# Two gated cross-attention layers with mixture-of-experts and structured feed-forward

A Trainium2 kernel in raw Bass, and a series of changes to it. Each change is traced through the code, then its result is given.

Sixteen sequences of 128 tokens are handled in four groups of four; the names of the semaphores follow a group from stage to stage. Layer 0's attention stacks keys and queries in `ks` and `qs`, scores them once on the PE for the row maxima, writes the negated maxima into a spare row of `qs`, and scores again transposed for the exponentials. The loop `mixture` then runs the experts of layer 0 for group g, with layer 1's attention for group g - 1 woven in at fixed steps such as `CP_AT`, and layer 1's feed-forward follows. Each of the five queues has its own program, and only semaphore counts order one queue against another; `Own` makes Pool and the vector queue wait for their own results.

## The inputs

The reference program's inputs, by name, type and shape:

~~~text
x: float32 [16, 128, 128]
ctx_1024: float32 [16, 120, 128]
g_xattn: float32 [2]
g_ffn: float32 [2]
L0_xattn_Wq: float32 [128, 128]
L0_xattn_bq: float32 [128]
L0_xattn_Wk: float32 [128, 128]
L0_xattn_bk: float32 [128]
L0_xattn_Wv: float32 [128, 128]
L0_xattn_bv: float32 [128]
L0_xattn_Wo: float32 [128, 128]
L0_xattn_bo: float32 [128]
L0_ffn_norm_scale: float32 [128]
L0_ffn_wg: float32 [128, 16]
L0_ffn_bg: float32 [16]
L0_ffn_w1: float32 [16, 128, 256]
L0_ffn_b1: float32 [16, 256]
L0_ffn_w2: float32 [16, 128, 128]
L0_ffn_b2: float32 [16, 128]
L1_xattn_Wq: float32 [128, 128]
L1_xattn_bq: float32 [128]
L1_xattn_Wk: float32 [128, 128]
L1_xattn_bk: float32 [128]
L1_xattn_Wv: float32 [128, 128]
L1_xattn_bv: float32 [128]
L1_ffn_W_exp: float32 [128, 512]
L1_ffn_b_exp: float32 [512]
L1_ffn_up_weights: float32 [9, 256, 2, 2]
L1_ffn_up_bias: float32 [512]
L1_ffn_down_weights: float32 [9, 256, 2, 2]
L1_ffn_W_con: float32 [512, 128]
L1_ffn_b_con: float32 [128]
L1_ffn_down_bias: float32 [128]
~~~

## The kernel

This version passes the check below. Parts that the changes do not touch are left out, as marked.

~~~python
from contextlib import ExitStack
import numpy as np
import concourse.bass as bass
from concourse import mybir
F32 = mybir.dt.float32
F32R = mybir.dt.float32r
ALU = mybir.AluOpType
ACT = mybir.ActivationFunctionType
AX = mybir.AxisListType
P = 128
GB = 4
LIMIT = 7.0
ALPHA = 1.702
EPS = 1e-5
GELU_LIMIT = float(LIMIT / (1.0 + np.exp(-ALPHA * LIMIT)))
class Own:
    def __init__(self, eng, sem):
        self.eng, self.sem, self.n, self.base = eng, sem, 0, 0
    def then_wait(self, ins):
        ins.then_inc(self.sem, 1)
        self.n += 1
        self.eng.wait_ge(self.sem, self.base + self.n)
    def mark(self, ins):
        ins.then_inc(self.sem, 1)
        self.n += 1
    def wait(self):
        self.eng.wait_ge(self.sem, self.base + self.n)
def flamingo_layers(nc, a, out):
    NT, NB, D = a["x"].shape
    M = a["ctx_1024"].shape[2]
    E = a["L0_ffn_wg"].shape[1]
    HD = 8
    H = D // HD
    HG = 4
    HR = H // HG
    G = NB // GB
    GT = GB * NT
    HID = a["L1_ffn_W_exp"].shape[1] * P
    HC = HID // P
    BLK = 16
    NBLK = P // BLK
    LOW, HIGH = HC * BLK, HC * NBLK
    NLOW, NHIGH = 4, 3
    assert 2 ** NLOW == BLK and 2 ** NHIGH == NBLK and HC == 4
    MAX_ROW, ZERO_ROW = 3, 7
    LAG, XT_AT, LG_AT, CX_AT, CQ_AT, CS_AT, EXP_AT, CP_AT, CV_AT, GT_AT = 3, 2, 3, 8, 9, 10, 11, 12, 13, 10
    NORM4 = 8
    HALF = NB // 2
    SCALE = HD ** -0.5
    assert NT == P and D == P and H == HG * HR
    with ExitStack() as ctx:
        def sb(name, shape, dt=F32):
            return ctx.enter_context(nc.sbuf_tensor(name, shape, dt))
        def sem(name):
            return ctx.enter_context(nc.semaphore(name))
# ... lines 56 to 62 left out
        w1_lo = sb("w1_lo", [P, E, 2, P], F32R)
        w2_sb = x_sb
        stats = sb("stats", [P, NB, 6])
        mean = sb("mean", [P, NB])
        rr = sb("rr", [P, 2, NB])
        rstd, rms = rr[:, 0, :], rr[:, 1, :]
        warm = sb("warm", [P, 2])
        rings = sb("rings", [P, 7, 2, GT])
        ident = sb("ident", [P, P])
        which = sb("which", [P, 32])
        NG = 4
        gates = sb("gates", [P, NG, GT])
        NW = 7
# ... lines 76 to 118 left out
        gate_rows = nc.dram_tensor("gate_rows", [2, E, GT], F32, kind="Internal").ap()
# ... lines 120 to 142 left out
        UP_L, UP_H, DN_L, DN_H, W_T, HALFWAY, TWO, ONE = range(8)
        def chunk(i, c):
            return mats[:, i, c * P:(c + 1) * P]
# ... lines 146 to 161 left out
        bank = [ctx.enter_context(nc.psum_tensor(f"bank{i}", [P, 512], F32)) for i in range(8)]
        SB, PK, PQ, TP, PO = bank[0:4], bank[4], bank[5], bank[6], bank[7]
        OF = (2, 3, 0, 1)
        def score_bank(b, n):
            return bank[(HG * b + n) % 3]
        def turned_bank(b, gg):
            return bank[3 + (HG * b + gg) % 3]
        names = """ld_x0 ld_x1 ld_x2 ld_x3 ld_wa ld_wb ld_kb ld_small ld_w2 ld_moe ld_exp ld_con ld_fly ctx_ld0 ctx_ld1 ctx_ld2 ctx_ld3 id_rdy consts qs_zero ks_fill
            tanh_rdy xr_rdy xn_rdy xn_turned bvb_rdy bo_mm v1_rdy xnt_rdy
            k0_mm kt_rdy k1_mm k1_rdy v_mm v_rdy q_mm qt_rdy ks_ld0 ks_ld1 qs_ld0 qs_ld1
            s_mm nt_rdy nt_turned mxr_rdy mx_ld0 mx_ld1 bo_rdy st_mm exp_rdy v_st pv_mm ot_rdy ot_turned on_rdy on_turned ont_rdy o_mm x1_rdy
            w1_split b1_rdy
            m_xn m_turned m_xnt m_xh m_xl m_lg_mm m_lgd m_exp m_gf m_g_turned gt_st m_gt m_ha m_hb m_gate0 m_gate1 m_gate2 m_gate3 m_sg m_eb m_eq
            m_ec m_s m_y m_ys m_ys_turned m_x2 c_xn c_turned c_xnt c_q c_qt c_s c_max c_exp c_p_turned c_pt c_pv c_x3
            ln2_var ln2_pow x1_st c_st c_rs x3_st d_rs m_xo m_cmp m_ties d_xn d_bias d_turned d_xnt d_h d_g d_o d_x4 d_out dve_own pool_own bw_ld0 bw_ld1
            sums_rdy up_mats up_mm1 up_ev1 up_mm2 up_ev2 ub_mm1 ub_ev1 ub_mm2 ub_rdy up_crossed up_turned wup_rdy
            dn_crossed dn_mm1 dn_ev1 dn_mm2 wd_rdy upb_rdy""".split()
        s = {n: sem(n) for n in names}
        CH = (SB[1], SB[3], PQ, SB[2], PO)
        def need(eng, name, value):
            if not isinstance(value, int) or value > 0:
                eng.wait_ge(s[name], value)
        def pipelined(eng, body):
            for g in range(G):
                body(g)
        def first(g):
            return isinstance(g, int) and g == 0
        def last(g):
            return isinstance(g, int) and g == G - 1
        def high(g):
            return xhl[:, :, :].rearrange("p s c -> p (s c)")[:, bass.ds((g % 2) * 2 * GT, GT)]
        def low(g):
            return xhl[:, :, :].rearrange("p s c -> p (s c)")[:, bass.ds((g % 2) * 2 * GT + GT, GT)]
        def stack_k(eng, g):
            eng.dma_start(ks[0:P:4, g % 2, :, :], kt_row[:, g, :]).then_inc(s[f"ks_ld{g % 2}"], 16)
        def stack_q(eng, g):
            eng.dma_start(qs[0:P:4, g % 2, :, :], q_rows[g]).then_inc(s[f"qs_ld{g % 2}"], 16)
        block = ctx.enter_context(nc.Block())
        @block.sync
        def _(sp):
            def rows_in(g):
                sp.dma_start(x_sb[:, g * GB:(g + 1) * GB, :],
                             a["x"][:, g * GB:(g + 1) * GB, :]).then_inc(s[f"ld_x{g}"], 16)
            sp.dma_start(wt[:, 0:4, :], a["weights"][:, 0:4, :]).then_inc(s["ld_wa"], 16)
            rows_in(0)
            sp.dma_start(wt[:, 4:NW, :], a["weights"][:, 4:NW, :]).then_inc(s["ld_wb"], 16)
            for g in range(1, G):
                rows_in(g)
            v = a["rows"]
            sp.dma_start(rows[:, :], bass.AP(tensor=v.tensor, offset=v.offset, ap=[[0, P], [1, v.shape[0]]])
                         ).then_inc(s["ld_small"], 16)
            sp.wait_ge(s["ks_fill"], 1)
            sp.wait_ge(s["kt_rdy"], 1)
            stack_k(sp, 0)
            sp.dma_start(flies, a["flies"]).then_inc(s["ld_fly"], 16)
            sp.wait_ge(s["qs_zero"], 1)
            sp.wait_ge(s["qt_rdy"], 1)
            stack_q(sp, 0)
            sp.wait_ge(s["ks_fill"], 2)
            sp.wait_ge(s["kt_rdy"], 2)
            stack_k(sp, 1)
            sp.dma_start(mats[:, W_T, :].rearrange("p (c d) -> p c d", c=HC), a["L1_ffn_W_exp"]).then_inc(s["ld_exp"], 16)
            sp.wait_ge(s["qs_zero"], 2)
            sp.wait_ge(s["qt_rdy"], 2)
            stack_q(sp, 1)
            sp.dma_start(wdn[:, :, :], a["L1_ffn_W_con"]).then_inc(s["ld_con"], 16)
            sp.dma_start(wg_sb[:, :], a["L0_ffn_wg"]).then_inc(s["ld_moe"], 16)
            sp.dma_start(b2_sb[:, :], a["L0_ffn_b2"]).then_inc(s["ld_moe"], 16)
            def stack_max(b):
                sp.wait_ge(s["mxr_rdy"], b + 1)
                sp.dma_start(qs[MAX_ROW:P:32, (b // GB) % 2, :, b % GB * P:(b % GB + 1) * P], mxr[:, b % 2, :]
                             ).then_inc(s[f"mx_ld{b % 2}"], 16)
            for b in range(NB):
                stack_max(b)
                g = b // GB + 1
                if b % GB == 0 and 2 <= g < G:
                    sp.wait_ge(s["kt_rdy"], g + 1)
                    sp.wait_ge(s["st_mm"], (g - 1) * GB * HG)
                    stack_k(sp, g)
                    sp.wait_ge(s["qt_rdy"], g + 1)
                    stack_q(sp, g)
                    sp.dma_start(qs[MAX_ROW:P:32, g % 2, :, :], qs[ZERO_ROW:P:32, g % 2, :, :]
                                 ).then_inc(s[f"qs_ld{g % 2}"], 16)
                if b in (10, 11):
                    sp.wait_ge(s["xr_rdy"], G)
                    part = slice((b - 10) * E // 2, (b - 9) * E // 2)
                    sp.dma_start(w2_sb[:, part, :], a["L0_ffn_w2"][:, part, :]).then_inc(s["ld_w2"], 16)
            for n in range(G * E):
                g, e = n // E, n % E
                sp.wait_ge(s["gt_st"], 16 * (g + 1))
                need(sp, "m_eq", n + 1 - NG)
                v = gate_rows[g % 2, e:e + 1, :]
                sp.dma_start(gates[:, n % NG, :], bass.AP(tensor=v.tensor, offset=v.offset, ap=[[0, P], [1, GT]])
                             ).then_inc(s[f"m_gate{n % NG}"], 16)
            for g in range(G + 1):
                seqs = slice(g * GB, (g + 1) * GB) if g < G - 1 else slice((g + G - 1) * 2, (g + G) * 2)
                sp.wait_ge(s["d_x4"], g + 1)
                sp.dma_start(out[:, seqs, :], xr[:, seqs, :]).then_inc(s["d_out"], 16)
            sp.wait_ge(s["d_out"], 16 * (G + 1))
        @block.gpsimd
        def _(pool):
# ... lines 263 to 265 left out
            pool.affine_select(out=ident[:, :], in_=ident[:, :], compare_op=ALU.not_equal, fill=1.0,
                               base=0, pattern=[[-1, P]], channel_multiplier=1).then_inc(s["id_rdy"], 1)
            pool.memset(qs[:, 0, :, :], 0.0).then_inc(s["qs_zero"], 1)
            NQ = E // 4
            def fetch(n):
                if n < NQ:
                    src = a["L0_ffn_w1"][:, 4 * n:4 * n + 4, :, :]
                    dst = bw[:, n % 2, :].rearrange("p (e t c) -> p e t c", e=4, t=2)
                    pool.dma_start(dst, src).then_inc(s[f"bw_ld{n % 2}"], 16)
            def fetched(n):
                pool.wait_ge(s[f"bw_ld{n % 2}"], 16 * (n // 2 + 1))
            def inverse_root(k, n, both, at=0):
                pool.wait_ge(s["ln2_var"], k)
                j = 2 if both else 1
                pool.tensor_tensor(cs[:, 1, 0:j, at:at + n], cs[:, 0, 0:j, at:at + n],
                                   minus_half[:, 0:1].unsqueeze(2).to_broadcast([P, j, n]), ALU.pow
                                   ).then_inc(s["ln2_pow"], 1)
            def swapped(t, width, S):
                v = t[:, 0:width]
                return bass.AP(tensor=v.tensor, offset=v.offset + S,
                               ap=[v.ap[0], [2 * S, width // (2 * S)], [-S, 2], [1, S]])
            def paired(t, width, S):
                v = t[:, 0:width]
                return bass.AP(tensor=v.tensor, offset=v.offset,
                               ap=[v.ap[0], [2 * S, width // (2 * S)], [S, 2], [1, S]])
            def straight(dst, w, src):
                own.mark(pool.tensor_tensor(dst, w, src, ALU.mult))
            def crossed(dst, w, src, S, width):
                own.mark(pool.tensor_tensor(paired(dst, width, S), paired(w, width, S), swapped(src, width, S), ALU.mult))
            def summed(dst, a_, b_):
                own.wait()
                own.then_wait(pool.tensor_tensor(dst, a_, b_, ALU.add))
# ... lines 298 to 327 left out
            def across(x, w, S):
                one, two = mats[:, ONE, :], mats[:, TWO, :]
                own.mark(pool.tensor_tensor(one.rearrange("p (c d) -> p c d", c=HC), x.rearrange("p (c d) -> p c d", c=HC),
                                            w[:, 0, :].unsqueeze(2).to_broadcast([P, HC, P]), ALU.mult))
                other = bass.AP(tensor=x.tensor, offset=x.offset + S * P,
                                ap=[x.ap[0]] + ([[2 * P, 2], [-P, 2], [1, P]] if S == 1 else [[-2 * P, 2], [P, 2], [1, P]]))
                own.then_wait(pool.tensor_tensor(two.rearrange("p (a b d) -> p a b d", a=2, b=2), other,
                                                 w[:, 1, :].rearrange("p (a b) -> p a b", a=2).unsqueeze(3).to_broadcast([P, 2, 2, P]), ALU.mult))
                return pool.tensor_tensor(x, one, two, ALU.add)
# ... lines 337 to 348 left out
            def split(q):
                fetched(q)
                src = bw[:, q % 2, :].rearrange("p (e t c) -> p e t c", e=4, t=2)
                hi, lo = w1_hi[:, 4 * q:4 * q + 4, :, :], w1_lo[:, 4 * q:4 * q + 4, :, :]
                own.then_wait(pool.tensor_copy(hi, src))
                ins = pool.tensor_tensor(lo, src, hi.bitcast(F32), ALU.subtract)
                ins.then_inc(s["w1_split"], 1)
                pool.wait_ge(s["w1_split"], q + 1)
                fetch(q + 2)
# ... lines 358 to 360 left out
            for g in range(G):
                rows_ = slice(g * GB, (g + 1) * GB)
                pool.tensor_tensor(xr[:, rows_, :], x_sb[:, rows_, :],
                                   bcast[:, BO, :].unsqueeze(1).to_broadcast([P, GB, D]), ALU.add).then_inc(s["xr_rdy"], 1)
            own.then_wait(pool.tensor_tensor(bcd[:, :], bcast[:, BC, :], bcast[:, BD, :], ALU.add))
            own.then_wait(pool.tensor_scalar(bcd[:, :], bcd[:, :], tg[:, 3:4], None, ALU.mult))
            own.then_wait(spread_high(DN_H, compact(ones_high[:, :], L2 + H2, (4, 2, 1), HIGH)))
            own.then_wait(spread_low(DN_L, compact(ones_low[:, :], L2 + 2 * H2, (8, 4, 2, 1), LOW)))
            pool.wait_ge(s["ld_con"], 16)
            own.then_wait(across(wdn_flat, dw2[:, 0, :, :], 2))
            across(wdn_flat, dw2[:, 1, :, :], 1).then_inc(s["dn_crossed"], 1)
            pool.wait_ge(s["dn_crossed"], 1)
            split(2)
            split(3)
            pool.wait_ge(s["up_ev2"], 1)
            own.then_wait(across(mats[:, W_T, :], ubw2[:, 0, :, :], 1))
            across(mats[:, W_T, :], ubw2[:, 1, :, :], 2).then_inc(s["up_crossed"], 1)
            pool.wait_ge(s["up_crossed"], 1)
            def up_bias_stages():
                pool.wait_ge(s["ub_rdy"], 1)
                for k in range(2):
# ... lines 382 to 386 left out
            def values1(g):
                seqs = slice(g * GB, (g + 1) * GB)
                pool.wait_ge(s["v_rdy"], 2 * G)
                pool.tensor_tensor(v1_all[:, seqs, :], v1_all[:, seqs, :],
                                   bcast[0:M, BV1, :].unsqueeze(1).to_broadcast([M, GB, D]), ALU.add).then_inc(s["v1_rdy"], 1)
            up_bias_stages()
            for i in range(G):
                values1(i)
            def norm_scales(stat, mean_, scales, n, both=False):
                j = 2 if both else 1
                d, v = pcs[:, 0, 0, 0:n], pcs[:, 1, 0, 0:n]
                var, root, sq = (pcs[:, i, 0:j, 0:n] for i in (2, 3, 4))
                own.mark(pool.tensor_tensor(mean_, stat[:, :, 1], stat[:, :, 4], ALU.add))
                own.mark(pool.tensor_tensor(d, stat[:, :, 1], stat[:, :, 4], ALU.subtract))
                own.then_wait(pool.tensor_tensor(v, stat[:, :, 2], stat[:, :, 5], ALU.add))
                own.mark(pool.tensor_scalar(mean_, mean_, 0.5, None, ALU.mult))
                own.mark(pool.tensor_scalar(d, d, 0.5, None, ALU.mult))
                own.then_wait(pool.tensor_scalar(v, v, 1.0 / D, EPS, ALU.mult, ALU.add))
                own.then_wait(pool.tensor_tensor(d, d, d, ALU.mult))
                own.then_wait(pool.tensor_tensor(var[:, 0, :], d, v, ALU.add))
                if both:
                    own.then_wait(pool.tensor_scalar(var[:, 1, :], var[:, 0, :], 1.0 + EPS, -EPS, ALU.mult, ALU.add))
                own.then_wait(pool.tensor_tensor(root, var, minus_half[:, 0:1].unsqueeze(2).to_broadcast([P, j, n]), ALU.pow))
                own.then_wait(pool.tensor_tensor(sq, root, root, ALU.mult))
                own.then_wait(pool.tensor_tensor(sq, sq, var, ALU.mult))
                own.then_wait(pool.tensor_scalar(sq, sq, -0.5, 1.5, ALU.mult, ALU.add))
                return pool.tensor_tensor(scales, root, sq, ALU.mult)
            def scaled_rows(dst, g, scales):
                rows_ = slice(g * GB, (g + 1) * GB)
                own.then_wait(pool.tensor_tensor(dst, xr[:, rows_, :],
                                                 mean[:, rows_].unsqueeze(2).to_broadcast([P, GB, D]), ALU.subtract))
                return pool.tensor_tensor(dst, dst, scales[:, rows_].unsqueeze(2).to_broadcast([P, GB, D]), ALU.mult)
            def norm2(half):
                b = slice(half * HALF, (half + 1) * HALF)
                pool.wait_ge(s["x1_st"], (half + 1) * HALF)
                own.then_wait(norm_scales(stats[:, b, :], mean[:, b], rr[:, :, b], HALF, True))
            def attn1_scales(g):
                pool.wait_ge(s["c_st"], g + 1)
                norm_scales(cst, cmean[:, :], crstd[:, :].unsqueeze(1), GB).then_inc(s["c_rs"], 1)
            def remainders(g):
                pool.wait_ge(s["m_xh"], g + 1)
                pool.tensor_tensor(low(g), xnt[:, :], high(g).bitcast(F32), ALU.subtract).then_inc(s["m_xl"], 1)
            def norm_rows(g):
                pool.wait_ge(s["x1_rdy"], (g + 1) * GB)
                need(pool, "m_turned", g)
                scaled_rows(xn[:, :, :], g, rms).then_inc(s["m_xn"], 1)
            def rows_again(g):
                need(pool, "c_turned", g)
                scaled_rows(xo, g, rstd).then_inc(s["m_xo"], 1)
            def router_ties(g):
                pool.wait_ge(s["m_cmp"], g)
                src = 3
                for k, step in enumerate((1, 2, 4, 8)):
                    dst = 4 + k % 2
                    own.mark(pool.tensor_copy(gw[:, dst, :, 0:step], gw[:, src, :, 0:step]))
                    ins = pool.tensor_tensor(gw[:, dst, :, step:E], gw[:, src, :, step:E],
                                             gw[:, src, :, 0:E - step], ALU.add)
                    if step < 8:
                        own.then_wait(ins)
                    src = dst
                ins.then_inc(s["m_ties"], 1)
            def with_biases(g):
                pool.wait_ge(s["d_xn"], g + 1)
                rows_ = xr[:, g * GB:(g + 1) * GB, :]
                pool.tensor_tensor(rows_, rows_, bcd[:, :].unsqueeze(1).to_broadcast([P, GB, D]), ALU.add
                                   ).then_inc(s["d_bias"], 1)
            def mixture(g):
                if first(g):
                    router_ties(1)
                    pool.wait_ge(s["m_gf"], 2)
                    remainders(1)
                    norm2(1)
                    norm_rows(2)
                else:
                    rows_again(g - 1)
                    if not last(g):
                        remainders(g + 1)
                    attn1_scales(g - 1)
                    if not last(g):
                        router_ties(g + 1)
                        pool.wait_ge(s["m_gf"], g + 2)
                    if g + 2 < G:
                        norm_rows(g + 2)
                    if last(g):
                        pool.wait_ge(s["x3_st"], G - 2)
                        norm_scales(stats[:, 0:2 * GB, :], mean[:, 0:2 * GB], rr[:, 0:1, 0:2 * GB], 2 * GB
                                    ).then_inc(s["d_rs"], 1)
                        rows_again(g)
                        with_biases(0)
                        with_biases(1)
            norm2(0)
            norm_rows(0)
            remainders(0)
            pool.wait_ge(s["m_gf"], 1)
            norm_rows(1)
            pipelined(pool, mixture)
            inverse_root(3, GB, False, GB)
            inverse_root(4, GB, False)
            with_biases(2)
            inverse_root(5, GB, False)
            with_biases(3)
        @block.scalar
        def _(act):
            def context_in(g):
                act.dma_start(ctx_t[:, g, :].rearrange("p (b m) -> p b m", b=GB),
                              a["ctx_1024"][:, g * GB:(g + 1) * GB, :]).then_inc(s[f"ctx_ld{g}"], 16)
# ... lines 493 to 498 left out
            def keys0(g):
                act.wait_ge(s["k0_mm"], g + 1)
                act.activation(kt_row[:, g, :], bank[4][:, 0:GB * M], ACT.Identity,
                               bias=bcol[:, CK0:CK0 + 1]).then_inc(s["kt_rdy"], 1)
            def keys1(g):
                act.wait_ge(s["k1_mm"], g + 1)
                act.activation(k1_all[:, g * GB * M:(g + 1) * GB * M], bank[5][:, 0:GB * M], ACT.Identity,
                               bias=bcol[:, CK1:CK1 + 1]).then_inc(s["k1_rdy"], 1)
            def both_values(g):
                for half in range(2):
                    b = g * GB + 2 * half
                    act.wait_ge(s["v_mm"], 2 * g + half + 1)
                    act.activation(v_all[:, b:b + 2, :], bank[6 + half][0:M, :].rearrange("p (u d) -> p u d", u=2),
                                   ACT.Copy).then_inc(s["v_rdy"], 1)
            def rows_t(g):
                act.wait_ge(s["xn_turned"], g + 1)
                if g >= 1:
                    act.wait_ge(s["q_mm"], g)
                act.activation(xnt[:, :], bank[3][:, :], ACT.Copy).then_inc(s["xnt_rdy"], 1)
            def queries(g):
                act.wait_ge(s["q_mm"], g + 1)
                act.activation(q_rows[g], bank[2][:, :], ACT.Identity,
                               bias=bcol[:, CQ0:CQ0 + 1]).then_inc(s["qt_rdy"], 1)
            act.wait_ge(s["ld_kb"], 16)
            for g in range(2):
                keys0(g)
                keys1(g)
                both_values(g)
            rows_t(0)
            keys0(2)
            queries(0)
            keys1(2)
            both_values(2)
            rows_t(1)
            queries(1)
            keys0(3)
            keys1(3)
            rows_t(2)
# ... lines 537 to 542 left out
            def spread_values(b):
                act.wait_ge(s["v_rdy"], b // 2 + 1)
                if b >= 2:
                    act.wait_ge(s["pv_mm"], b - 1)
                for i in range(2):
                    ins = act.activation(
                        vst[:, b % 2, :, :].rearrange("p (x i) c -> p x i c", i=2)[:, :, i, 16 * i:16 * i + HD],
                        v_all[:, b, 0:D].rearrange("p (x i d) -> p x i d", i=2, d=HD)[:, :, i, :], ACT.Copy)
                ins.then_inc(s["v_st"], 1)
            def exps(b, gg):
                n = b * HG + gg
                act.wait_ge(s["st_mm"], n + 1)
                act.activation(prob[b % 2][:, gg, :], turned_bank(b, gg)[0:M, :], ACT.Exp, scale=SCALE).then_inc(s["exp_rdy"], 1)
            def heads_out(b):
                act.wait_ge(s["pv_mm"], b + 1)
                act.activation(ot[:, :], PO[:, 0:2 * P], ACT.Copy).then_inc(s["ot_rdy"], 1)
            def turned_max(b):
                act.wait_ge(s["nt_turned"], b + 1)
                need(act, f"mx_ld{b % 2}", 16 * (b // 2))
                act.activation(mxr[:, b % 2, :], TP[0:HG * HR, 0:P], ACT.Copy).then_inc(s["mxr_rdy"], 1)
            def attn_t(b):
                act.wait_ge(s["on_turned"], b + 1)
                act.activation(ont[:, :], TP[:, 0:P], ACT.Copy).then_inc(s["ont_rdy"], 1)
            def normed_t(g):
                act.wait_ge(s["m_turned"], g + 1)
                need(act, "m_xl", g)
                act.activation(xnt[:, :], (SB[0] if first(g) else PQ)[:, :], ACT.Copy, scale=bcol[:, CNS:CNS + 1]
                               ).then_inc(s["m_xnt"], 1)
            def high_t(g):
                act.wait_ge(s["m_xnt"], g + 1)
                act.activation(high(g), xnt[:, :], ACT.Copy).then_inc(s["m_xh"], 1)
            def router_exp(g):
                act.wait_ge(s["m_lgd"], g + 1)
                act.activation(gw[:, 1, :, :], gw[:, 0, :, :], ACT.Exp).then_inc(s["m_exp"], 1)
            def gates_t(g):
                act.wait_ge(s["m_g_turned"], g + 1)
                need(act, "gt_st", 16 * (g - 1))
                need(act, "m_y", (g - 2) * E + 1)
                act.activation(gt[:, g % 2, :], (SB[0] if first(g) else PO)[0:E, :], ACT.Copy).then_inc(s["m_gt"], 1)
                act.wait_ge(s["m_gt"], g + 1)
                need(act, "m_eq", (g - 1) * E)
                act.dma_start(gate_rows[g % 2, :, :], gt[:, g % 2, :]).then_inc(s["gt_st"], 16)
            def taken(mm, dst, src, done):
                act.wait_ge(s[mm], 1)
                act.activation(dst, src, ACT.Copy).then_inc(s[done], 1)
            act.wait_ge(s["consts"], 1)
            turned_max(0)
# ... lines 590 to 592 left out
            for b in range(NB + 2):
# ... lines 594 to 611 left out
                    normed_t(0)
                if 0 <= b - 2:
                    attn_t(b - 2)
                if b < NB:
                    exps(b, 2)
                    exps(b, 3)
                if b == NB - 2:
                    high_t(0)
                    taken("dn_mm1", mats[:, HALFWAY, :], SB[1][:, :], "dn_ev1")
                if b + 1 < NB:
                    spread_values(b + 1)
            def attn1_xt(g):
                act.wait_ge(s["c_turned"], g + 1)
                act.activation(xct, TP[:, :], ACT.Copy).then_inc(s["c_xnt"], 1)
            def attn1_qt(g):
                act.wait_ge(s["c_q"], g + 1)
                act.activation(qt, TP[:, :], ACT.Identity, bias=bcol[:, CQ1:CQ1 + 1]).then_inc(s["c_qt"], 1)
            def attn1_exp(g):
                act.wait_ge(s["c_max"], g + 1)
# ... lines 631 to 633 left out
            def attn1_pt(g):
                act.wait_ge(s["c_p_turned"], g + 1)
                act.activation(p1t, TP[0:M, :], ACT.Copy).then_inc(s["c_pt"], 1)
            def mixed(g):
                act.wait_ge(s["m_y"], g * E + E)
                act.activation(ys, SB[0][:, :], ACT.Copy).then_inc(s["m_ys"], 1)
            def mixture(g):
                for e in range(E):
# ... lines 642 to 644 left out
                    act.activation(esg[:, e % 2, :], SB[1 + e % 2][:, :], ACT.Gelu_apprx_sigmoid,
                                   bias=b1_in[:, 0, e:e + 1]).then_inc(s["m_sg"], 1)
                    act.wait_ge(s["m_hb"], n)
                    need(act, "m_ec", n - 2)
                    act.activation(eb[:, e % 2, :], (SB[3], PK)[e % 2][:, :], ACT.Identity,
                                   bias=b1c[:, e:e + 1]).then_inc(s["m_eb"], 1)
                    if e == LAG - 1 and not first(g):
                        mixed(g - 1)
# ... lines 653 to 661 left out
                    if e == EXP_AT and not first(g):
                        attn1_exp(g - 1)
                    if e == CP_AT and not first(g):
                        attn1_pt(g - 1)
                    if e == GT_AT + 1 and not last(g):
                        gates_t(g + 1)
            def hidden_xt(g):
                act.wait_ge(s["d_turned"], g + 1)
                act.activation(xnts[g % 2], (TP if g == 0 else PK)[:, :], ACT.Copy).then_inc(s["d_xnt"], 1)
            def hidden(g, c):
                need(act, "d_o", g - 1)
                act.wait_ge(s["d_h"], g * HC + c + 1)
                act.activation(hid[g % 2][c], CH[(g * HC + c) % 5][:, :], ACT.Gelu, bias=upb[:, c:c + 1]).then_inc(s["d_g"], 1)
            def hidden_half(c, i):
                g, t = G - 1, slice(i * GT // 2, (i + 1) * GT // 2)
                act.wait_ge(s["d_o"], g - 1)
                act.wait_ge(s["d_h"], (g + i) * HC + c + 1)
                act.activation(hid[g % 2][c][:, t], CH[((g + i) * HC + c) % 5][:, t], ACT.Gelu, bias=upb[:, c:c + 1]).then_inc(s["d_g"], 1)
            pipelined(act, mixture)
            hidden_xt(0)
# ... lines 682 to 703 left out
        def _(pe):
            pe.wait_ge(s["id_rdy"], 1)
            def keys0(g):
                pe.wait_ge(s[f"ctx_ld{g}"], 16)
                if g >= 1:
                    pe.wait_ge(s["kt_rdy"], g)
                pe.matmul(bank[4][:, 0:GB * M], wt[:, WK0, :], ctx_t[:, g, :], start=True, stop=True).then_inc(s["k0_mm"], 1)
            def keys1(g):
                if g >= 1:
                    pe.wait_ge(s["k1_rdy"], g)
                pe.matmul(bank[5][:, 0:GB * M], wt[:, WK1, :], ctx_t[:, g, :], start=True, stop=True).then_inc(s["k1_mm"], 1)
            def both_values(g):
                for half in range(2):
                    if g >= 1:
                        pe.wait_ge(s["v_rdy"], 2 * g - 1 + half)
                    for u in (2 * half, 2 * half + 1):
                        mm = pe.matmul(bank[6 + half][0:M, (u % 2) * 2 * D:(u % 2 + 1) * 2 * D],
                                       ctx_t[:, g, u * M:(u + 1) * M],
                                       wt[:, WV0:WV0 + 2, :].rearrange("p i c -> p (i c)"), start=True, stop=True)
                    mm.then_inc(s["v_mm"], 1)
            def turn_rows0(g):
                pe.wait_ge(s["xn_rdy"], g + 1)
# ... lines 726 to 730 left out
            def queries(g):
                pe.wait_ge(s["xnt_rdy"], g + 1)
                if g >= 1:
                    pe.wait_ge(s["qt_rdy"], g)
                pe.matmul(bank[2][:, :], wt[:, WQ0, :], xnt[:, :], start=True, stop=True).then_inc(s["q_mm"], 1)
            pe.wait_ge(s["ld_wa"], 16)
            for g in range(2):
# ... lines 738 to 751 left out
            def rows_of(b):
                return (b // GB) % 2, slice(b % GB * M, (b % GB + 1) * M), slice(b % GB * P, (b % GB + 1) * P)
            def phase(b, half):
                ahead = b + 2
                if 0 <= b < NB:
                    i, mc, tc = rows_of(b)
                    pe.wait_ge(s[f"mx_ld{b % 2}"], 16 * (b // 2 + 1))
                    need(pe, "exp_rdy", b * HG + 2 * half - 1)
                if ahead < NB:
                    ia, ma, ta = rows_of(ahead)
                    if ahead % GB == 0 and half == 0:
                        pe.wait_ge(s[f"ks_ld{ia}"], 16 * (ahead // (2 * GB) + 1))
                        pe.wait_ge(s[f"qs_ld{ia}"], 16 * (2 * (ahead // (2 * GB)) + 1))
                    need(pe, "nt_rdy", ahead * HG + 2 * half - 1)
                for r in range(HR):
                    for j in range(2):
                        if 0 <= b < NB:
                            gg = 2 * half + j
                            mm = pe.matmul(turned_bank(b, gg)[0:M, r * P:(r + 1) * P], ks[32 * gg:32 * gg + 32, i, r, mc],
                                           qs[32 * gg:32 * gg + 32, i, r, tc], start=True, stop=True)
                            if r == HR - 1:
                                mm.then_inc(s["st_mm"], 1)
                        if ahead < NB:
                            n = 2 * half + j
# ... lines 776 to 780 left out
            def turn_max(b):
                pe.wait_ge(s["nt_rdy"], (b + 1) * HG)
                need(pe, "x1_rdy", b - 3)
                pe.transpose(TP[0:HG * HR, 0:P], nt[:, b % 2, :, :].rearrange("p g c -> p (g c)"), ident[:, :]).then_inc(s["nt_turned"], 1)
            def values(b):
                pe.wait_ge(s["exp_rdy"], (b + 1) * HG)
                pe.wait_ge(s["v_st"], b + 1)
                need(pe, "on_rdy", b)
# ... lines 789 to 806 left out
            def project(b):
                pe.wait_ge(s["ont_rdy"], b + 1)
                pe.matmul(TP[:, 0:P], ont[:, :], wt[:, WO0, :], start=True, stop=True).then_inc(s["o_mm"], 1)
# ... lines 810 to 827 left out
            def keep_busy(bk, n):
                for _ in range(n):
                    pe.matmul(bk[:, 0:2 * P], ident[:, :], wt[:, WK0:WK0 + 2, :].rearrange("p i c -> p (i c)"),
                              start=True, stop=True)
# ... lines 832 to 844 left out
            def products(bk, m, rhs, done):
                for c in range(HC):
                    mm = pe.matmul(bk[:, c * P:(c + 1) * P], chunk(m, c), rhs(c), start=True, stop=True)
                mm.then_inc(s[done], 1)
            def bias_products(rhs, done):
                for c in range(HC):
                    mm = pe.matmul(PO[:, c:c + 1], chunk(UP_L if done == "ub_mm1" else UP_H, c), rhs[:, c:c + 1], start=True, stop=True)
                mm.then_inc(s[done], 1)
# ... lines 853 to 857 left out
            def down_first():
                pe.wait_ge(s["dn_crossed"], 1)
                products(SB[1], DN_H, lambda c: wdn[:, c, :], "dn_mm1")
            def down_second():
                pe.wait_ge(s["dn_ev1"], 1)
                products(SB[1], DN_L, lambda c: chunk(HALFWAY, c), "dn_mm2")
# ... lines 864 to 915 left out
            HA, HB_, Y = SB[1:3], (SB[3], PK), SB[0]
# ... lines 917 to 957 left out
            def attn1_q(g):
                pe.wait_ge(s["c_xnt"], g + 1)
                pe.matmul(TP[:, :], wt[:, WQ1, :], xct, start=True, stop=True).then_inc(s["c_q"], 1)
# ... lines 961 to 1024 left out
            def hidden_out(g, us):
# ... lines 1026 to 1031 left out
                if 3 in us or g == G - 1:
                    mm.then_inc(s["d_o"], 1)
            every = range(GB)
            pe.wait_ge(s["wup_rdy"], 1)
# ... lines 1036 to 1071 left out
            hidden_out(3, every[2:])
        @block.vector
        def _(dve):
            own = Own(dve, s["dve_own"])
            dve.wait_ge(s["id_rdy"], 1)
            own.then_wait(dve.tensor_reduce(which[:, :], ident[:, :].rearrange("p (g c) -> p c g", c=32), AX.X, ALU.add))
            keys_of = which[:, MAX_ROW:MAX_ROW + 1].unsqueeze(2).to_broadcast([P, HR, GB * M])
            dve.tensor_copy(ks[:, 0, :, :], keys_of).then_inc(s["ks_fill"], 1)
            def variances(n, stat, mean_, both=False, at=0):
                c = slice(at, at + n)
                own.mark(dve.tensor_tensor(mean_, stat[:, :, 1], stat[:, :, 4], ALU.add))
                own.mark(dve.tensor_tensor(cs[:, 2, 0, c], stat[:, :, 1], stat[:, :, 4], ALU.subtract))
                own.mark(dve.tensor_tensor(cs[:, 3, 0, c], stat[:, :, 2], stat[:, :, 5], ALU.add))
                own.wait()
                own.mark(dve.tensor_scalar(mean_, mean_, 0.5, None, ALU.mult))
                own.mark(dve.tensor_tensor(cs[:, 2, 0, c], cs[:, 2, 0, c], cs[:, 2, 0, c], ALU.mult))
                own.mark(dve.tensor_scalar(cs[:, 3, 0, c], cs[:, 3, 0, c], 1.0 / D, EPS, ALU.mult, ALU.add))
                own.wait()
                ins = dve.scalar_tensor_tensor(cs[:, 0, 0, c], cs[:, 2, 0, c], 0.25, cs[:, 3, 0, c],
                                               ALU.mult, ALU.add)
                if both:
                    own.then_wait(ins)
                    ins = dve.tensor_scalar(cs[:, 0, 1, c], cs[:, 0, 0, c], 1.0 + EPS, -EPS, ALU.mult, ALU.add)
                ins.then_inc(s["ln2_var"], 1)
            def refined(k, n, rstd_, j=1, at=0):
                dve.wait_ge(s["ln2_pow"], k)
                root, sq, v = (cs[:, i, 0:j, at:at + n] for i in (1, 4, 0))
                own.then_wait(dve.tensor_tensor(sq, root, root, ALU.mult))
# ... lines 1100 to 1102 left out
            def normed_rows(g):
                for u in range(GB):
                    b = g * GB + u
                    ins = dve.tensor_scalar(xn_all[:, b, :], x_sb[:, b, :], mean[:, b:b + 1], rstd[:, b:b + 1],
                                            ALU.subtract, ALU.mult)
                ins.then_inc(s["xn_rdy"], 1)
            def row_stats0(g):
                dve.wait_ge(s[f"ld_x{g}"], 16)
                for b in range(g * GB, (g + 1) * GB):
                    own.mark(dve.bn_stats(stats[:, b, :], x_sb[:, b, :]))
            row_stats0(0)
            own.wait()
            variances(GB, stats[:, 0:GB, :], mean[:, 0:GB])
            dve.tensor_copy(ks[:, 1, :, :], keys_of).then_inc(s["ks_fill"], 1)
            for g in range(1, G):
                row_stats0(g)
# ... lines 1119 to 1134 left out
            def maxima(b, n):
                dve.wait_ge(s["s_mm"], b * HG + n + 1)
                dve.tensor_reduce(nt[:, b % 2, OF[n], :], score_bank(b, n)[:, 0:HR * M].rearrange("p (r m) -> p r m", r=HR),
                                  AX.X, ALU.max, negate=True).then_inc(s["nt_rdy"], 1)
# ... lines 1139 to 1161 left out
            def router_ties(g):
                fourth = top[:, :, 3:4].to_broadcast([P, GB, E])
                own.mark(dve.tensor_tensor(gw[:, 2, :, :], lg[:, :, :], fourth, ALU.is_gt))
                own.mark(dve.tensor_tensor(gw[:, 3, :, :], lg[:, :, :], fourth, ALU.is_equal))
                own.wait()
                own.mark(dve.tensor_reduce(gs[:, 0, :], gw[:, 2, :, :], AX.X, ALU.add))
                src = 3
                for k, step in enumerate((1, 2, 4, 8)):
                    dst = 4 + k % 2
                    own.mark(dve.tensor_copy(gw[:, dst, :, 0:step], gw[:, src, :, 0:step]))
                    own.mark(dve.tensor_tensor(gw[:, dst, :, step:E], gw[:, src, :, step:E],
                                               gw[:, src, :, 0:E - step], ALU.add))
                    own.wait()
                    src = dst
            def router_above(g):
                fourth = top[:, :, 3:4].to_broadcast([P, GB, E])
                own.mark(dve.tensor_tensor(gw[:, 2, :, :], lg[:, :, :], fourth, ALU.is_gt))
                dve.tensor_tensor(gw[:, 3, :, :], lg[:, :, :], fourth, ALU.is_equal).then_inc(s["m_cmp"], 1)
# ... lines 1180 to 1249 left out
            def attn1_maxima(g):
                dve.wait_ge(s["c_s"], g + 1)
                dve.tensor_reduce(mx1[:, :], TP[:, 0:GB * M].rearrange("p (b m) -> p b m", b=GB),
                                  AX.X, ALU.max, negate=True).then_inc(s["c_max"], 1)
            def attn1_sums(g):
                dve.wait_ge(s["c_exp"], (g + 1) * GB)
                own.then_wait(dve.reciprocal(rs1[:, 0, :], sm1[:, :]))
                own.mark(dve.tensor_scalar(rs1[:, 1, :], rs1[:, 0, :], tg[:, 1:2], None, ALU.mult))
# ... lines 1258 to 1363 left out
def by_row_groups(v):
    return v.reshape((4, 4, 8) + v.shape[1:]).swapaxes(0, 1).swapaxes(1, 2).reshape(v.shape)
# ... lines 1366 to 1374 left out
def compacted(co, high):
    k, n = co.shape[0], co.shape[2]
    v = co.reshape(k, 2, n // P, 8, 16)
    if high:
        return np.tile(v.transpose(4, 0, 1, 2, 3), (8, 1, 1, 1, 1)).reshape(P, -1)
    return np.repeat(v.transpose(3, 0, 1, 2, 4), 16, axis=0).reshape(P, -1)
# ... lines 1381 to 1409 left out
def kernel(**inputs):
# ... lines 1411 to 1414 left out
    for name, v in laid_out({k: np.asarray(v) for k, v in inputs.items()}).items():
        v = np.ascontiguousarray(v)
        arrays[f"in_{name}"] = v
        aps[name] = nc.dram_tensor(f"in_{name}", v.shape, mybir.dt.from_np(v.dtype), kind="ExternalInput").ap()
    shape = arrays["in_x"].shape
    out = nc.dram_tensor("out", shape, F32, kind="ExternalOutput").ap()
# ... lines 1421 to 1424 left out
~~~

## The check

Each version is built for the chip and then run in the instruction-level simulator with its race detector on. The run must end, and the outputs must be finite and agree with the reference within bounds. A version can fail by a data race (a PSUM bank conflict among them), a semaphore race, a deadlock, NaN or inf, wrong values, a read of memory that it has not written, or a refusal by the build. The simulator fills memory that was never written with NaN and refuses most reads of bytes that still belong to an earlier tile.

## Change 1, to the kernel above

This one passes the check and is taken as given; some later changes start from it.

~~~diff
--- before.py
+++ after.py
@@ -43,7 +43,7 @@
     NLOW, NHIGH = 4, 3
     assert 2 ** NLOW == BLK and 2 ** NHIGH == NBLK and HC == 4
     MAX_ROW, ZERO_ROW = 3, 7
-    LAG, XT_AT, LG_AT, CX_AT, CQ_AT, CS_AT, EXP_AT, CP_AT, CV_AT, GT_AT = 3, 2, 3, 8, 9, 10, 11, 12, 13, 10
+    LAG, XT_AT, LG_AT, CX_AT, CQ_AT, CS_AT, EXP_AT, CP_AT, CV_AT, GT_AT = 3, 2, 3, 8, 9, 10, 11, 13, 14, 10
     NORM4 = 8
     HALF = NB // 2
     SCALE = HD ** -0.5
@@ -66,6 +66,7 @@
         mean = sb("mean", [P, NB])
         rr = sb("rr", [P, 2, NB])
         rstd, rms = rr[:, 0, :], rr[:, 1, :]
+        shift = sb("shift", [P, 2, NB])
         warm = sb("warm", [P, 2])
         rings = sb("rings", [P, 7, 2, GT])
         ident = sb("ident", [P, P])
@@ -173,7 +174,7 @@
             w1_split b1_rdy
             m_xn m_turned m_xnt m_xh m_xl m_lg_mm m_lgd m_exp m_gf m_g_turned gt_st m_gt m_ha m_hb m_gate0 m_gate1 m_gate2 m_gate3 m_sg m_eb m_eq
             m_ec m_s m_y m_ys m_ys_turned m_x2 c_xn c_turned c_xnt c_q c_qt c_s c_max c_exp c_p_turned c_pt c_pv c_x3
-            ln2_var ln2_pow x1_st c_st c_rs x3_st d_rs m_xo m_cmp m_ties d_xn d_bias d_turned d_xnt d_h d_g d_o d_x4 d_out dve_own pool_own bw_ld0 bw_ld1
+            ln2_var ln2_pow x1_st x1_sc c_st c_rs x3_st d_rs m_xo m_cmp m_ties d_xn d_bias d_turned d_xnt d_h d_g d_o d_x4 d_out dve_own pool_own bw_ld0 bw_ld1
             sums_rdy up_mats up_mm1 up_ev1 up_mm2 up_ev2 ub_mm1 ub_ev1 ub_mm2 ub_rdy up_crossed up_turned wup_rdy
             dn_crossed dn_mm1 dn_ev1 dn_mm2 wd_rdy upb_rdy""".split()
         s = {n: sem(n) for n in names}
@@ -420,19 +421,15 @@
                 b = slice(half * HALF, (half + 1) * HALF)
                 pool.wait_ge(s["x1_st"], (half + 1) * HALF)
                 own.then_wait(norm_scales(stats[:, b, :], mean[:, b], rr[:, :, b], HALF, True))
+                own.then_wait(pool.tensor_tensor(shift[:, :, b], rr[:, :, b],
+                                                 mean[:, b].unsqueeze(1).to_broadcast([P, 2, HALF]), ALU.mult))
+                pool.tensor_scalar(shift[:, :, b], shift[:, :, b], -1.0, None, ALU.mult).then_inc(s["x1_sc"], 1)
             def attn1_scales(g):
                 pool.wait_ge(s["c_st"], g + 1)
                 norm_scales(cst, cmean[:, :], crstd[:, :].unsqueeze(1), GB).then_inc(s["c_rs"], 1)
             def remainders(g):
                 pool.wait_ge(s["m_xh"], g + 1)
                 pool.tensor_tensor(low(g), xnt[:, :], high(g).bitcast(F32), ALU.subtract).then_inc(s["m_xl"], 1)
-            def norm_rows(g):
-                pool.wait_ge(s["x1_rdy"], (g + 1) * GB)
-                need(pool, "m_turned", g)
-                scaled_rows(xn[:, :, :], g, rms).then_inc(s["m_xn"], 1)
-            def rows_again(g):
-                need(pool, "c_turned", g)
-                scaled_rows(xo, g, rstd).then_inc(s["m_xo"], 1)
             def router_ties(g):
                 pool.wait_ge(s["m_cmp"], g)
                 src = 3
@@ -456,29 +453,22 @@
                     pool.wait_ge(s["m_gf"], 2)
                     remainders(1)
                     norm2(1)
-                    norm_rows(2)
                 else:
-                    rows_again(g - 1)
                     if not last(g):
                         remainders(g + 1)
                     attn1_scales(g - 1)
                     if not last(g):
                         router_ties(g + 1)
                         pool.wait_ge(s["m_gf"], g + 2)
-                    if g + 2 < G:
-                        norm_rows(g + 2)
                     if last(g):
                         pool.wait_ge(s["x3_st"], G - 2)
                         norm_scales(stats[:, 0:2 * GB, :], mean[:, 0:2 * GB], rr[:, 0:1, 0:2 * GB], 2 * GB
                                     ).then_inc(s["d_rs"], 1)
-                        rows_again(g)
                         with_biases(0)
                         with_biases(1)
             norm2(0)
-            norm_rows(0)
             remainders(0)
             pool.wait_ge(s["m_gf"], 1)
-            norm_rows(1)
             pipelined(pool, mixture)
             inverse_root(3, GB, False, GB)
             inverse_root(4, GB, False)
@@ -571,6 +561,20 @@
             def high_t(g):
                 act.wait_ge(s["m_xnt"], g + 1)
                 act.activation(high(g), xnt[:, :], ACT.Copy).then_inc(s["m_xh"], 1)
+            def scaled(dst, g, j):
+                act.wait_ge(s["x1_sc"], g // 2 + 1)
+                for u in range(GB):
+                    b = g * GB + u
+                    ins = act.activation(dst[:, u, :], xr[:, b, :], ACT.Identity,
+                                         scale=rr[:, j, b:b + 1], bias=shift[:, j, b:b + 1])
+                return ins
+            def norm_rows(g):
+                act.wait_ge(s["x1_rdy"], (g + 1) * GB)
+                need(act, "m_turned", g)
+                scaled(xn, g, 1).then_inc(s["m_xn"], 1)
+            def rows_again(g):
+                need(act, "c_turned", g)
+                scaled(xo, g, 0).then_inc(s["m_xo"], 1)
             def router_exp(g):
                 act.wait_ge(s["m_lgd"], g + 1)
                 act.activation(gw[:, 1, :, :], gw[:, 0, :, :], ACT.Exp).then_inc(s["m_exp"], 1)
@@ -615,9 +619,13 @@
                 if b < NB:
                     exps(b, 2)
                     exps(b, 3)
+                if b == NB - 4:
+                    norm_rows(0)
                 if b == NB - 2:
                     high_t(0)
                     taken("dn_mm1", mats[:, HALFWAY, :], SB[1][:, :], "dn_ev1")
+                if b == NB:
+                    norm_rows(1)
                 if b + 1 < NB:
                     spread_values(b + 1)
             def attn1_xt(g):
@@ -665,6 +673,10 @@
                         attn1_pt(g - 1)
                     if e == GT_AT + 1 and not last(g):
                         gates_t(g + 1)
+                    if e == E - 3:
+                        rows_again(g)
+                    if e == E - 2 and g + 2 < G:
+                        norm_rows(g + 2)
             def hidden_xt(g):
                 act.wait_ge(s["d_turned"], g + 1)
                 act.activation(xnts[g % 2], (TP if g == 0 else PK)[:, :], ACT.Copy).then_inc(s["d_xnt"], 1)
~~~

## Change 2, on top of change 1

~~~diff
--- before.py
+++ after.py
@@ -43,7 +43,7 @@
     NLOW, NHIGH = 4, 3
     assert 2 ** NLOW == BLK and 2 ** NHIGH == NBLK and HC == 4
     MAX_ROW, ZERO_ROW = 3, 7
-    LAG, XT_AT, LG_AT, CX_AT, CQ_AT, CS_AT, EXP_AT, CP_AT, CV_AT, GT_AT = 3, 2, 3, 8, 9, 10, 11, 13, 14, 10
+    LAG, XT_AT, LG_AT, CX_AT, CQ_AT, CS_AT, EXP_AT, CP_AT, CV_AT, GT_AT = 3, 2, 3, 8, 9, 10, 11, 12, 13, 10
     NORM4 = 8
     HALF = NB // 2
     SCALE = HD ** -0.5
@@ -412,11 +412,6 @@
                 own.then_wait(pool.tensor_tensor(sq, sq, var, ALU.mult))
                 own.then_wait(pool.tensor_scalar(sq, sq, -0.5, 1.5, ALU.mult, ALU.add))
                 return pool.tensor_tensor(scales, root, sq, ALU.mult)
-            def scaled_rows(dst, g, scales):
-                rows_ = slice(g * GB, (g + 1) * GB)
-                own.then_wait(pool.tensor_tensor(dst, xr[:, rows_, :],
-                                                 mean[:, rows_].unsqueeze(2).to_broadcast([P, GB, D]), ALU.subtract))
-                return pool.tensor_tensor(dst, dst, scales[:, rows_].unsqueeze(2).to_broadcast([P, GB, D]), ALU.mult)
             def norm2(half):
                 b = slice(half * HALF, (half + 1) * HALF)
                 pool.wait_ge(s["x1_st"], (half + 1) * HALF)
@@ -619,13 +614,9 @@
                 if b < NB:
                     exps(b, 2)
                     exps(b, 3)
-                if b == NB - 4:
-                    norm_rows(0)
                 if b == NB - 2:
                     high_t(0)
                     taken("dn_mm1", mats[:, HALFWAY, :], SB[1][:, :], "dn_ev1")
-                if b == NB:
-                    norm_rows(1)
                 if b + 1 < NB:
                     spread_values(b + 1)
             def attn1_xt(g):
~~~

This change sets `CP_AT` and `CV_AT` to 12 and 13, deletes `scaled_rows`, and removes the calls `norm_rows(0)` and `norm_rows(1)` from the Activation loop over `b`. Two things are to be checked: whether `attn1_pt` at `CP_AT` still finds its `c_p_turned` wait satisfiable in the new order, and whether `m_xn` reaches every count that the readers of `xn` wait for.

`attn1_pt(g - 1)` stands at step 12, one step after `attn1_exp(g - 1)` at `EXP_AT` 11 and ahead of `rows_again(g)` at `E - 3`. The two `attn1` calls carry `not first(g)`, so Activation first meets them in `mixture(1)`, after the whole loop over `b`. The exponentials still precede the copy of their transpose, and `scaled_rows` had no caller left.

In the printed lines `xn` is written only by `norm_rows`, one `m_xn` per call. The calls that remain are at `if e == E - 2 and g + 2 < G:`, so `norm_rows(2)` and `norm_rows(3)`: two increments for four groups, both inside Activation's `mixture`. The PE's transpose of group 0's `xn` needs `m_xn` 1.

Activation cannot get to `mixture(0)` without that transpose. In its loop, `high_t(0)` at `b == NB - 2` waits for `m_xnt` 1, given by `normed_t(0)`, which waits for `m_turned` 1. So `m_turned` needs `m_xn` 1, `m_xn` needs `norm_rows(2)`, and `norm_rows(2)` lies behind `m_turned` 1. The count stays 0, and `pv_mm` from any `values` behind the halted transpose is lost too, which can stop Activation sooner still, at the `pv_mm` wait of `heads_out` or `spread_values`. Group 1's missing call would bite only later.

Verdict: it deadlocks.

Result: the version deadlocked.

~~~text
DeadlockException: Deadlock detected!
simulate(): machine quiescent with 37 timeline(s) still parked — deadlock:
  core 0 I-1053: parked on SemWait { wait: SyncWait { sync_type: semaphore, id: 151, ant_name: Some("pv_mm"), wait_mode: sem_ge_imm, wait_value: Some(14), wait_reg: None }, receive_overhead_ns: 8 }
  core 0 I-1055: parked on DeviceAcquire { device: Engine { engine: Activation, component: WAIT_STAGE }, role: OTHER, parts: DeviceParts { mask: 65535, mode: 0 } }
  core 0 I-1057: parked on DeviceAcquire { device: Engine { engine: Activation, component: WAIT_STAGE }, role: OTHER, parts: DeviceParts { mask: 65535, mode: 0 } }
  core 0 I-1059: parked on DeviceAcquire { device: Engine { engine: Activation, component: WAIT_STAGE }, role: OTHER, parts: DeviceParts { mask: 65535, mode: 0 } }
[cut]
~~~

## Change 3, to the kernel above

~~~diff
--- before.py
+++ after.py
@@ -42,7 +42,6 @@
     LOW, HIGH = HC * BLK, HC * NBLK
     NLOW, NHIGH = 4, 3
     assert 2 ** NLOW == BLK and 2 ** NHIGH == NBLK and HC == 4
-    MAX_ROW, ZERO_ROW = 3, 7
     LAG, XT_AT, LG_AT, CX_AT, CQ_AT, CS_AT, EXP_AT, CP_AT, CV_AT, GT_AT = 3, 2, 3, 8, 9, 10, 11, 12, 13, 10
     NORM4 = 8
     HALF = NB // 2
@@ -168,7 +167,7 @@
             return bank[3 + (HG * b + gg) % 3]
         names = """ld_x0 ld_x1 ld_x2 ld_x3 ld_wa ld_wb ld_kb ld_small ld_w2 ld_moe ld_exp ld_con ld_fly ctx_ld0 ctx_ld1 ctx_ld2 ctx_ld3 id_rdy consts qs_zero ks_fill
             tanh_rdy xr_rdy xn_rdy xn_turned bvb_rdy bo_mm v1_rdy xnt_rdy
-            k0_mm kt_rdy k1_mm k1_rdy v_mm v_rdy q_mm qt_rdy ks_ld0 ks_ld1 qs_ld0 qs_ld1
+            k0_mm kt_rdy k1_mm k1_rdy v_mm v_rdy q_mm qt_rdy ks_ld0 ks_ld1 qs_ld0 qs_ld1 ks_ld2 ks_ld3 qs_ld2 qs_ld3
             s_mm nt_rdy nt_turned mxr_rdy mx_ld0 mx_ld1 bo_rdy st_mm exp_rdy v_st pv_mm ot_rdy ot_turned on_rdy on_turned ont_rdy o_mm x1_rdy
             w1_split b1_rdy
             m_xn m_turned m_xnt m_xh m_xl m_lg_mm m_lgd m_exp m_gf m_g_turned gt_st m_gt m_ha m_hb m_gate0 m_gate1 m_gate2 m_gate3 m_sg m_eb m_eq
@@ -192,10 +191,16 @@
             return xhl[:, :, :].rearrange("p s c -> p (s c)")[:, bass.ds((g % 2) * 2 * GT, GT)]
         def low(g):
             return xhl[:, :, :].rearrange("p s c -> p (s c)")[:, bass.ds((g % 2) * 2 * GT + GT, GT)]
-        def stack_k(eng, g):
-            eng.dma_start(ks[0:P:4, g % 2, :, :], kt_row[:, g, :]).then_inc(s[f"ks_ld{g % 2}"], 16)
-        def stack_q(eng, g):
-            eng.dma_start(qs[0:P:4, g % 2, :, :], q_rows[g]).then_inc(s[f"qs_ld{g % 2}"], 16)
+        def stack_k(eng, g, groups):
+            for i in groups:
+                eng.dma_start(ks[32 * i:32 * i + HD, g % 2, :, :],
+                              kt_row[32 * i:32 * i + 32, g, :]
+                              ).then_inc(s[f"ks_ld{g}"], 16)
+        def stack_q(eng, g, groups):
+            for i in groups:
+                eng.dma_start(qs[32 * i:32 * i + HD, g % 2, :, :],
+                              q_rows[g][32 * i:32 * i + 32, :]
+                              ).then_inc(s[f"qs_ld{g}"], 16)
         block = ctx.enter_context(nc.Block())
         @block.sync
         def _(sp):
@@ -212,36 +217,27 @@
                          ).then_inc(s["ld_small"], 16)
             sp.wait_ge(s["ks_fill"], 1)
             sp.wait_ge(s["kt_rdy"], 1)
-            stack_k(sp, 0)
+            stack_k(sp, 0, range(HG))
             sp.dma_start(flies, a["flies"]).then_inc(s["ld_fly"], 16)
             sp.wait_ge(s["qs_zero"], 1)
             sp.wait_ge(s["qt_rdy"], 1)
-            stack_q(sp, 0)
+            stack_q(sp, 0, range(HG // 2))
             sp.wait_ge(s["ks_fill"], 2)
             sp.wait_ge(s["kt_rdy"], 2)
-            stack_k(sp, 1)
+            stack_k(sp, 1, range(HG))
             sp.dma_start(mats[:, W_T, :].rearrange("p (c d) -> p c d", c=HC), a["L1_ffn_W_exp"]).then_inc(s["ld_exp"], 16)
             sp.wait_ge(s["qs_zero"], 2)
             sp.wait_ge(s["qt_rdy"], 2)
-            stack_q(sp, 1)
+            stack_q(sp, 1, range(HG))
             sp.dma_start(wdn[:, :, :], a["L1_ffn_W_con"]).then_inc(s["ld_con"], 16)
             sp.dma_start(wg_sb[:, :], a["L0_ffn_wg"]).then_inc(s["ld_moe"], 16)
             sp.dma_start(b2_sb[:, :], a["L0_ffn_b2"]).then_inc(s["ld_moe"], 16)
             def stack_max(b):
                 sp.wait_ge(s["mxr_rdy"], b + 1)
-                sp.dma_start(qs[MAX_ROW:P:32, (b // GB) % 2, :, b % GB * P:(b % GB + 1) * P], mxr[:, b % 2, :]
+                sp.dma_start(qs[HD:P:32, (b // GB) % 2, :, b % GB * P:(b % GB + 1) * P], mxr[:, b % 2, :]
                              ).then_inc(s[f"mx_ld{b % 2}"], 16)
             for b in range(NB):
                 stack_max(b)
-                g = b // GB + 1
-                if b % GB == 0 and 2 <= g < G:
-                    sp.wait_ge(s["kt_rdy"], g + 1)
-                    sp.wait_ge(s["st_mm"], (g - 1) * GB * HG)
-                    stack_k(sp, g)
-                    sp.wait_ge(s["qt_rdy"], g + 1)
-                    stack_q(sp, g)
-                    sp.dma_start(qs[MAX_ROW:P:32, g % 2, :, :], qs[ZERO_ROW:P:32, g % 2, :, :]
-                                 ).then_inc(s[f"qs_ld{g % 2}"], 16)
                 if b in (10, 11):
                     sp.wait_ge(s["xr_rdy"], G)
                     part = slice((b - 10) * E // 2, (b - 9) * E // 2)
@@ -370,8 +366,19 @@
             own.then_wait(across(wdn_flat, dw2[:, 0, :, :], 2))
             across(wdn_flat, dw2[:, 1, :, :], 1).then_inc(s["dn_crossed"], 1)
             pool.wait_ge(s["dn_crossed"], 1)
+            def stack(g):
+                pool.wait_ge(s["ks_fill"], 2)
+                pool.wait_ge(s["kt_rdy"], g + 1)
+                pool.wait_ge(s["qt_rdy"], g + 1)
+                pool.wait_ge(s["st_mm"], (g - 1) * GB * HG)
+                stack_k(pool, g, range(HG))
+                stack_q(pool, g, range(HG))
+                pool.dma_start(qs[HD:P:32, g % 2, :, :], qs[HD + 1:P:32, g % 2, :, :]
+                               ).then_inc(s[f"qs_ld{g}"], 16)
+            stack(2)
             split(2)
             split(3)
+            stack(3)
             pool.wait_ge(s["up_ev2"], 1)
             own.then_wait(across(mats[:, W_T, :], ubw2[:, 0, :, :], 1))
             across(mats[:, W_T, :], ubw2[:, 1, :, :], 2).then_inc(s["up_crossed"], 1)
@@ -760,8 +767,8 @@
                 if ahead < NB:
                     ia, ma, ta = rows_of(ahead)
                     if ahead % GB == 0 and half == 0:
-                        pe.wait_ge(s[f"ks_ld{ia}"], 16 * (ahead // (2 * GB) + 1))
-                        pe.wait_ge(s[f"qs_ld{ia}"], 16 * (2 * (ahead // (2 * GB)) + 1))
+                        pe.wait_ge(s[f"ks_ld{ahead // GB}"], 16 * HG)
+                        pe.wait_ge(s[f"qs_ld{ahead // GB}"], 16 * (HG + ahead // (2 * GB)))
                     need(pe, "nt_rdy", ahead * HG + 2 * half - 1)
                 for r in range(HR):
                     for j in range(2):
@@ -1075,7 +1082,7 @@
             own = Own(dve, s["dve_own"])
             dve.wait_ge(s["id_rdy"], 1)
             own.then_wait(dve.tensor_reduce(which[:, :], ident[:, :].rearrange("p (g c) -> p c g", c=32), AX.X, ALU.add))
-            keys_of = which[:, MAX_ROW:MAX_ROW + 1].unsqueeze(2).to_broadcast([P, HR, GB * M])
+            keys_of = which[:, HD:HD + 1].unsqueeze(2).to_broadcast([P, HR, GB * M])
             dve.tensor_copy(ks[:, 0, :, :], keys_of).then_inc(s["ks_fill"], 1)
             def variances(n, stat, mean_, both=False, at=0):
                 c = slice(at, at + n)
~~~

This change stacks keys and queries by one DMA per head group with semaphores per sequence group, moves the maximum's row to `HD`, and moves the stacking of groups 2 and 3 to the Pool queue. Two things are to be checked: whether `qs_ld0` to `qs_ld3` reach the counts that `phase` waits for, and whether row `HD` of `ks` and `qs` pairs the one with the negated maximum.

`stack_q` now takes `groups`, so every call that fits it is in the diff, and each DMA adds 16. Group 1 gets `range(HG)`: four DMAs, 64, against a wait of 16 * (4 + 0) = 64. Groups 2 and 3 get four from Pool plus the copy of the zero row: 80, against 16 * (4 + 1) = 80. Group 0 gets `stack_q(sp, 0, range(HG // 2))` and nothing else: two DMAs, 32. `phase` with `ahead` 0 waits for `qs_ld0` of 16 * (4 + 0) = 64.

The PE halts there, ahead of its first score. `s_mm` stays 0, so `maxima(0, 0)` waits for 1 and `nt_rdy` stays 0. No maximum is turned, `stack_max(0)` on sync never sees `mxr_rdy` 1, and the `st_mm` 16 that `stack(2)` needs cannot come. No queue holds another DMA that adds to `qs_ld0`.

As for the row, `which[:, HD:HD + 1]` is 1 where the partition modulo 32 is 8, and `qs[HD:P:32, ...]` takes the maxima on partitions 8, 40, 72 and 104. The pairing is right but never used: the program stands still at `qs_ld0`.

Verdict: it deadlocks.

Result: the version deadlocked.

~~~text
DeadlockException: Deadlock detected!
simulate(): machine quiescent with 54 timeline(s) still parked — deadlock:
  core 0 I-1746: parked on DeviceAcquire { device: Engine { engine: PE, component: WAIT_STAGE }, role: OTHER, parts: DeviceParts { mask: 65535, mode: 0 } }
  core 0 I-1746: parked on SemWait { wait: SyncWait { sync_type: semaphore, id: 139, ant_name: Some("qs_ld0"), wait_mode: sem_ge_imm, wait_value: Some(64), wait_reg: None }, receive_overhead_ns: 29 }
  core 0 I-1747: parked on DeviceAcquire { device: Engine { engine: PE, component: WAIT_STAGE }, role: OTHER, parts: DeviceParts { mask: 65535, mode: 0 } }
  core 0 I-1748: parked on DeviceAcquire { device: Engine { engine: PE, component: WAIT_STAGE }, role: OTHER, parts: DeviceParts { mask: 65535, mode: 0 } }
[cut]
~~~

## Change 4, on top of change 1

This one passes the check and is taken as given; later changes start from it.

~~~diff
--- before.py
+++ after.py
@@ -412,11 +412,6 @@
                 own.then_wait(pool.tensor_tensor(sq, sq, var, ALU.mult))
                 own.then_wait(pool.tensor_scalar(sq, sq, -0.5, 1.5, ALU.mult, ALU.add))
                 return pool.tensor_tensor(scales, root, sq, ALU.mult)
-            def scaled_rows(dst, g, scales):
-                rows_ = slice(g * GB, (g + 1) * GB)
-                own.then_wait(pool.tensor_tensor(dst, xr[:, rows_, :],
-                                                 mean[:, rows_].unsqueeze(2).to_broadcast([P, GB, D]), ALU.subtract))
-                return pool.tensor_tensor(dst, dst, scales[:, rows_].unsqueeze(2).to_broadcast([P, GB, D]), ALU.mult)
             def norm2(half):
                 b = slice(half * HALF, (half + 1) * HALF)
                 pool.wait_ge(s["x1_st"], (half + 1) * HALF)
~~~

## Change 5, on top of change 4

~~~diff
--- before.py
+++ after.py
@@ -619,8 +619,6 @@
                 if b == NB - 2:
                     high_t(0)
                     taken("dn_mm1", mats[:, HALFWAY, :], SB[1][:, :], "dn_ev1")
-                if b == NB:
-                    norm_rows(1)
                 if b + 1 < NB:
                     spread_values(b + 1)
             def attn1_xt(g):
~~~

This change removes the call `norm_rows(1)` that the Activation program makes at `b == NB`. Two things are to be checked: whether the `m_turned` wait in `norm_rows(2)` can be met, and whether `m_xn` reaches every count that the readers of `xn` wait for.

`norm_rows(2)` begins, after its `x1_rdy` wait, with `need(act, "m_turned", g)`, a count of 2, since `xn` is one buffer and group 1's rows must be transposed before group 2's replace them. `m_turned` rises by one for each transpose of `xn` on the PE. `norm_rows(0)` at `b == NB - 4` still supplies group 0, which brings `m_turned` to 1. The second increment must come from the transpose of group 1, and `normed_t(1)` waits for the same 2 through `act.wait_ge(s["m_turned"], g + 1)`.

`m_xn` rises once per `norm_rows`. The calls left are `norm_rows(0)` in the loop over `b`, then `norm_rows(2)` and `norm_rows(3)` at `E - 2` of `mixture(0)` and `mixture(1)`: three increments for four groups. The transpose of group 1 needs `m_xn` 2, and after the first increment the next one on Activation's queue is the one at the end of `norm_rows(2)`.

That closes the circle. The PE waits for `m_xn` 2 while it stands at 1; `norm_rows(2)` would raise it, but Activation stops ahead of it, at `normed_t(1)`, which waits for `m_turned` 2 while that stands at 1. That call comes before step `E - 2` of `mixture(0)`, since `gates_t(1)` at step 11 rests on its result; `norm_rows(2)` would wait for the same 2; and `m_turned` rises only when the PE moves. Both queues are stopped for good.

Verdict: it deadlocks.

Result: the version deadlocked.

~~~text
DeadlockException: Deadlock detected!
simulate(): machine quiescent with 13 timeline(s) still parked — deadlock:
  Core 0: ACT waits for PE, PE waits for ACT.
  Core 0: ACT is stuck at I-1119 (EventSemaphore, just before kernel.py:554): m_turned (Sem162) is 1 and must be >= 2. PE I-2952 (Matmult, kernel.py:819) would add 1, but comes 4 instructions after I-2948, where PE is stuck; 2 more instructions would add to it.
  Core 0: PE is stuck at I-2948 (EventSemaphore, just before kernel.py:819): m_xn (Sem161) is 1 and must be >= 2. ACT I-1212 (Activation, kernel.py:563) would add 1, but comes 64 instructions after I-1119, where ACT is stuck; 1 more instruction would add to it.
  Core 0: PL is stuck at I-536 (TensorCopy, kernel.py:433): m_cmp (Sem209) 
~~~
